# A change to a kernel

A Trainium2 kernel in raw Bass. Each change is traced through the code before it is run; then its result is given, and at the end why.

## The inputs

From the reference program:

~~~python
kernel_name = 'mk_decoder_preln_d2_seqx_r8_9543f6'
~~~

The reference program's inputs, by name, type and shape:

~~~text
x: float32 [8, 128, 256]
ctx_2048: float32 [8, 128, 256]
itok_BxS_0_1023: int32 [8, 128]
L0_attn_w_query: float32 [256, 2048]
L0_attn_wkv_a: float32 [256, 128]
L0_attn_wkv_b: float32 [64, 3072]
L0_attn_kv_norm_w: float32 [64]
L0_attn_out_proj_w: float32 [2048, 256]
L0_xattn_W_kvc: float32 [256, 64]
L0_xattn_W_dq: float32 [256, 96]
L0_xattn_W_uq: float32 [96, 2048]
L0_xattn_W_qr: float32 [96, 1024]
L0_xattn_W_uk: float32 [64, 2048]
L0_xattn_W_kr: float32 [64, 64]
L0_xattn_W_uv: float32 [64, 2048]
L0_xattn_W_o: float32 [2048, 256]
L0_ffn_gate_w: float32 [32, 256]
L0_ffn_gate_b: float32 [32]
L0_ffn_w_gate: float32 [32, 256, 128]
L0_ffn_b_gate: float32 [32, 128]
L0_ffn_w_up: float32 [32, 256, 128]
L0_ffn_b_up: float32 [32, 128]
L0_ffn_w_down: float32 [32, 128, 256]
L0_ffn_b_down: float32 [32, 256]
L1_attn_norm_w: float32 [256]
L1_attn_in_proj_w: float32 [1024, 256]
L1_attn_conv_w: float32 [512, 1, 4]
L1_attn_conv_b: float32 [512]
L1_attn_x_proj_w: float32 [33, 512]
L1_attn_dt_w: float32 [512, 1]
L1_attn_dt_b: float32 [512]
L1_attn_A_log: float32 [512, 16]
L1_attn_D_param: float32 [512]
L1_attn_out_proj_w: float32 [256, 512]
L1_xattn_w: float32 [256]
L1_xattn_u: float32 [256]
L1_ffn_w1: float32 [1024, 256]
L1_ffn_w2: float32 [256, 1024]
~~~

## The kernel

This version passes the check below. Parts that the changes do not touch are left out, as marked.

~~~python
import concourse.bass as bass
from concourse import mybir
from contextlib import ExitStack
fp32 = mybir.dt.float32
bf16 = mybir.dt.bfloat16
i32 = mybir.dt.int32
u32 = mybir.dt.uint32
ALU = mybir.AluOpType
ACT = mybir.ActivationFunctionType
AX = mybir.AxisListType
P = 128
NB = 8
D = 256
DC = D // P
# ... lines 15 to 23 left out
I = 128
# ... lines 25 to 38 left out
        self.eng, self.sem, self.base, self.n = eng, sem, 0, 0
# ... lines 40 to 48 left out
        self.before, self.per = self.n, per
# ... lines 50 to 53 left out
def decoder(nc, a, out):
    ctx = ExitStack()
    with ctx:
# ... lines 57 to 60 left out
        ps = ctx.enter_context(nc.psum_tensor("ps", [P, 8, 512], fp32))
# ... lines 62 to 76 left out
        ident = view(at, P); at += P
# ... lines 78 to 87 left out
        stats = view(at, NB * 6, "p (b k) -> p b k", b=NB); at += NB * 6
# ... lines 89 to 91 left out
        rstd, both = scales[:, 0], scales[:, 1]
# ... lines 93 to 137 left out
        class Norm:
            def __init__(self, tag, parts=((0, NB),), banks=(0, 1)):
                self.parts, self.banks = parts, banks
                self.stats_in = sem(tag + "_stats_in")
# ... lines 142 to 146 left out
            def dve_stats(self, eng, b):
                eng.bn_stats(stats[:, b, :], x[:, b, :]).then_inc(self.stats_in, 1)
            def dve_variance(self, eng, k=0):
                eng.wait_ge(self.stats_in, self.parts[k][1])
                for b in range(*self.parts[k]):
                    eng.bn_aggr(mv[:, b, :], stats[:, b, :]).then_inc(self.var_ready, 1)
            def dve_begin(self, eng, k):
                for b in range(*self.parts[k]):
                    self.dve_stats(eng, b)
# ... lines 156 to 162 left out
            def dve(self, eng, begun=False):
                if not begun:
                    for b in range(NB):
                        self.dve_stats(eng, b)
# ... lines 167 to 169 left out
            def pool_half(self, eng, k):
                first, end = self.parts[k]
                some = slice(first, end)
                eng.wait_ge(self.var_ready, end)
                eng.tensor_scalar(var_eps[:, some], mv[:, some, 1], LN_EPS, None, ALU.add).then_inc(self.rstd_ready, 1)
                eng.wait_ge(self.rstd_ready, 2 * k + 1)
                eng.tensor_tensor(rstd[:, some], var_eps[:, some], neg_half.to_broadcast([P, end - first]),
# ... lines 177 to 180 left out
            def pool_inverse_rms(self, eng, k, step, ms, dst):
# ... lines 182 to 187 left out
                eng.tensor_scalar(ms[:, some], ms[:, some], 1e-24 / D, None, ALU.max).then_inc(step, 1)
# ... lines 189 to 191 left out
            def pe(self, eng, tiles=(0, NB)):
                for b in range(*tiles):
# ... lines 194 to 196 left out
                    for c in range(DC):
                        at = (b % 2) * D + c * P
                        t = eng.transpose(ps[:, self.banks[(b // 2) % 2], at:at + P], h[:, b, c * P:(c + 1) * P], ident)
                    if b % 2:
                        t.then_inc(self.hT_done, 1)
            def act(self, eng, scale=None, pairs=(0, NB // 2), into=None):
                for k in range(*pairs):
                    eng.wait_ge(self.hT_done, k + 1)
                    src = ps[:, self.banks[k % 2], :].rearrange("p (b c t) -> p c b t", b=2, c=DC)
                    dst = hT[:, :, k * D:(k + 1) * D].rearrange("p c (b t) -> p c b t", b=2)
                    if into:
                        for c in range(DC):
                            t = eng.activation(into[c][:, 2 * k:2 * k + 2, 1:], src[:, c], ACT.Copy)
                        t.then_inc(self.hT_ready, 1)
                    elif scale is None:
                        eng.activation(dst, src, ACT.Copy).then_inc(self.hT_ready, 1)
                    else:
                        for c in range(DC):
                            t = eng.activation(dst[:, c], src[:, c], ACT.Copy, scale=scale[:, c:c + 1])
# ... lines 216 to 240 left out
        def pe_key_tokens(eng, L, K, bank, latents):
            eng.wait_ge(K.latent, latents)
            eng.wait_ge(K.rotated, 2)
            for b in range(NB):
                t = eng.transpose(ps[:, bank, b * R:(b + 1) * R], L["key"][0:R, 0, b * P:(b + 1) * P], ident[0:R, 0:R])
# ... lines 246 to 265 left out
        def act_key_latent(eng, L, K, half):
            eng.wait_ge(K.raw, half + 1)
            raw = ps[0:R, K.banks[half], :]
            eng.activation(L["key"][0:R, 0, half_of[half]], raw, ACT.Copy).then_inc(K.latent, 1)
            eng.activation(L["key"][R:P, 1, half_of[half]], raw, ACT.Copy).then_inc(K.latent, 1)
# ... lines 271 to 277 left out
        def act_key_place(eng, L, K, half, latent=False):
            ts = half_of[half]
            eng.wait_ge(K.rotated, half + 1)
            eng.activation(L["key"][0:R, 1, ts], L["key"][R:P, 0, ts], ACT.Copy).then_inc(K.placed, 1)
            if latent:
                eng.wait_ge(K.latent, half + 1)
                eng.activation(L["key"][R:P, 1, ts], L["key"][0:R, 0, ts], ACT.Copy).then_inc(K.placed, 1)
        def act_key_tokens(eng, L, K, bank):
            eng.wait_ge(K.tok_done, 1)
            eng.activation(L["kvn"], ps[:, bank, :].rearrange("p (b r) -> p b r", b=NB), ACT.Copy).then_inc(K.tok, 1)
# ... lines 288 to 307 left out
        def pe_vo(eng, name, m, bank):
            for pair in range(2):
                for e in range(2):
                    head = 4 * m + 2 * pair + e
                    t = eng.matmul(ps[e * R:(e + 1) * R, bank, pair * D:(pair + 1) * D],
# ... lines 313 to 316 left out
        with nc.Block() as block:
# ... lines 318 to 347 left out
            def _(eng):
                eng.memset(ident, 0.0).then_inc(s_const, 1)
# ... lines 350 to 353 left out
                eng.affine_select(out=ident, in_=ident, compare_op=ALU.not_equal, fill=1.0, base=0,
# ... lines 355 to 364 left out
                eng.tensor_copy(ident_b, ident).then_inc(s_const, 1)
# ... lines 366 to 404 left out
            def _(eng):
                for half in range(2):
                    act_key_latent(eng, LX, keysX, half)
                def absorbed(c):
                    eng.wait_ge(absA_done, c + 1)
                    dst = LA["wq"][:, c].rearrange("p (q e) m -> p q (e m)", e=2)
                    for e in range(2):
                        eng.activation(dst[:, :, 192 * e:192 * e + R], ps[:, 2 + e, :].rearrange("p (q r) -> p q r", r=R),
                                       ACT.Copy).then_inc(absA_ready, 1)
# ... lines 414 to 424 left out
                for g in range(2):
                    eng.wait_ge(absX_done, g + 1)
                    for e in range(2):
                        dst = LX["wq"][0:QC, 0, 8 * g:8 * g + 8].rearrange("p (q e) m -> p q (e m)", e=2)
                        src = ps[0:QC, ABSX_BANK[g], :].rearrange("p (q e r) -> p q e r", q=4, e=2)
                        t = eng.activation(dst[:, :, 192 * e:192 * e + R], src[:, :, e], ACT.Copy)
                    t.then_inc(absX_ready, 1)
                for n in (0, 2):
                    dst, src = vo_pair("A", n, VO_BANK[n])
                    eng.wait_ge(vo_done, n + 1)
                    eng.activation(dst, src, ACT.Copy).then_inc(vo_out["act"], 1)
# ... lines 436 to 523 left out
        hd = nc.dram_tensor("tokens", (T, D), fp32).ap()
        ys = nc.dram_tensor("expert_out", (RUNS * P, D), fp32).ap()
        wdn = view(A0, 8192, "p (e m) -> p e m", e=E)
        bias_gu = view(A0 + 10240, 2 * E, "p (e k) -> p e k", k=2)
        bias_dn = view(A0 + 10304, D)
# ... lines 529 to 534 left out
        stats_in, var_ready, eps_ready, rstd_ready = sem("stats_in"), sem("var_ready"), sem("eps_ready"), sem("rstd_ready")
# ... lines 536 to 540 left out
        with nc.Block() as block:
# ... lines 542 to 558 left out
            def _(eng):
# ... lines 560 to 581 left out
                def turn_probs(i):
# ... lines 583 to 585 left out
                    for j in range(GH):
                        t = eng.transpose(ps[:, 4, j * P:(j + 1) * P], pr[:, i % 3, j, :], ident)
# ... lines 588 to 597 left out
                def output(i):
# ... lines 599 to 602 left out
                    for j in range(GH // 2):
                        t = eng.matmul(ps[:, BANK_O[name], 0:D], uT[:, i % 2, j, :],
# ... lines 605 to 607 left out
                def turn_norm(name, b, i):
# ... lines 609 to 613 left out
                    for c in range(DC):
                        t = eng.transpose(ps[:, 4, c * P:(c + 1) * P], h[:, b, c * P:(c + 1) * P], ident)
# ... lines 616 to 664 left out
            def _(eng):
# ... lines 666 to 695 left out
                def residual(name, b):
                    n = end_no[name, b]
                    eng.wait_ge(o_done, last_of[name, b] + 1)
                    eng.tensor_tensor(x[:, b], x[:, b], ps[:, BANK_O[name], 0:D], ALU.add).then_inc(res_ready, 1)
                    eng.wait_ge(res_ready, n + 1)
                    eng.bn_stats(stats[:, b, :], x[:, b, :]).then_inc(stats_in, 1)
                    eng.wait_ge(stats_in, n + 1)
                    eng.bn_aggr(mv[:, b, :], stats[:, b, :]).then_inc(var_ready, 1)
# ... lines 704 to 748 left out
            def _(eng):
# ... lines 750 to 759 left out
                def probs(i):
# ... lines 761 to 763 left out
                    eng.activation(prT[:, i % 2].rearrange("p a e t -> p (a e t)"), ps[:, 4, :],
                                   ACT.Copy).then_inc(prT_ready, 1)
                def mixed(i):
# ... lines 767 to 769 left out
                    eng.activation(uT[:, i % 2], ps[:, 5, 0:2 * P].rearrange("p (a s) -> p a s", a=2),
                                   ACT.Copy).then_inc(uT_ready, 1)
                for t in range(SPAN + 1):
# ... lines 773 to 776 left out
                    if t < 4:
                        dst, src = vo_pair("X", t, BANK_O["X"])
                        eng.wait_ge(voX_done, t + 1)
                        eng.activation(dst, src, ACT.Copy).then_inc(voX_out, 1)
                    if t in turn_at:
                        name, b = turn_at[t]
                        eng.wait_ge(hT_done, end_no[name, b] + 1)
                        eng.activation(hT[:, :, b * P:(b + 1) * P], ps[:, 4, 0:D].rearrange("p (c t) -> p c t", c=DC),
                                       ACT.Copy).then_inc(hT_ready, 1)
                    if t in after_at:
                        name, b = after_at[t]
                        if name == "A":
                            eng.wait_ge(small_done, end_no[name, b] + 1)
                            eng.activation(LX["qc"][0:QC, b * P:(b + 1) * P], ps[0:QC, 4, 0:P], ACT.Copy).then_inc(small_ready, 1)
# ... lines 791 to 856 left out
        with nc.Block() as block:
# ... lines 858 to 909 left out
            def _(eng):
# ... lines 911 to 913 left out
                for k in range(2):
                    ns = slice(HM * k, HM * (k + 1))
                    eng.wait_ge(blk_ready, k + 1)
                    eng.activation(id_blk[:, 0, ns], at_blk[:, ns], ACT.Copy, scale=iotaT).then_inc(id_ready, 1)
                    for b in range(NB // 2 * k, NB // 2 * (k + 1)):
                        ns = slice(b * TOPK, (b + 1) * TOPK)
                        eng.activation(id_blk[:, 1, ns], at_blk[:, ns], ACT.Copy, scale=float(b)).then_inc(id_ready, 1)
            @block.tensor
            def _(eng):
# ... lines 923 to 931 left out
                eng.matmul(ps[0:1, 7, 0:NBLK], owner, ident[:, 0:NBLK], start=True, stop=True).then_inc(map_done, 1)
# ... lines 933 to 959 left out
        with nc.Block() as block:
# ... lines 961 to 985 left out
            def _(eng):
                def turn(s):
# ... lines 988 to 991 left out
                    for c in range(DC):
                        t = eng.transpose(ps[:, d, c * P:(c + 1) * P], xin[:, u, c * P:(c + 1) * P], ident)
# ... lines 994 to 1007 left out
                def down(s):
# ... lines 1009 to 1013 left out
                    eng.matmul(ps[:, 6 + d, 0:D], act_[:, d], wdn[:, bass.ds(e, 1), :].rearrange("p a m -> p (a m)"),
# ... lines 1015 to 1021 left out
                for g in range(2):
                    t = eng.transpose(ps[:, 4, g * P:(g + 1) * P],
                                      spread[:, 4 * g:4 * g + 4].rearrange("p b e -> p (b e)"), ident)
# ... lines 1025 to 1037 left out
            def _(eng):
                def tokens(s):
# ... lines 1040 to 1043 left out
                    eng.activation(xinT[:, d], ps[:, d, 0:D].rearrange("p (c t) -> p c t", c=DC),
                                   ACT.Copy).then_inc(xT_ready, 1)
# ... lines 1046 to 1051 left out
                def rows(s):
# ... lines 1053 to 1056 left out
                    eng.activation(yout[:, u], ps[:, 6 + s % 2, 0:D], ACT.Copy).then_inc(y_ready, 1)
                e_a = eng.alloc_register("e_a")
                def up_weights(s):
# ... lines 1060 to 1063 left out
                    eng.activation(wcur[:, s % 2, :, I:2 * I],
                                   wgu[:, :, bass.ds(e, 1), I:2 * I].rearrange("p c a m -> p c (a m)"),
                                   ACT.Copy).then_inc(wu_ready, 1)
# ... lines 1067 to 1073 left out
                eng.activation(weightT, ps[:, 4, 0:2 * P].rearrange("p (g t) -> p g t", g=2), ACT.Copy).then_inc(wT_ready, 1)
# ... lines 1075 to 1141 left out
        HALVES = ((0, NB // 2), (NB // 2, NB))
# ... lines 1143 to 1237 left out
        def out_project(eng, b, tiles):
            for c in tiles:
                t = eng.matmul(ps[:, OUT_BANK[b], 0:D], yg[:, c, b * P:(b + 1) * P], w_out[:, c, :],
                               start=c == 0, stop=c == CT - 1)
            return t
        with nc.Block() as block:
# ... lines 1244 to 1256 left out
            def _(eng):
# ... lines 1258 to 1277 left out
                for b in range(NB):
                    rows = slice((b % 4) * E, (b % 4 + 1) * E)
                    t = eng.matmul(ps[:, b, 0:D], weightT[rows, b // 4], bias_dn[rows],
# ... lines 1281 to 1310 left out
                for b in range(NB):
                    t = eng.transpose(ps[:, 7, b * E:(b + 1) * E], bcf[2 * E:3 * E, b * P:(b + 1) * P],
                                      ident[2 * E:3 * E, 2 * E:3 * E])
                t.then_inc(btok_done, 1)
                def turn_dtu(c):
# ... lines 1316 to 1322 left out
                    for b in range(NB):
                        at = (b % 4) * P
                        t = eng.transpose(ps[:, r + b // 4, at:at + P], dtu[:, c, b * P:(b + 1) * P], ident)
                    t.then_inc(dtuT_done, 1)
                def dBu_in(s):
# ... lines 1328 to 1337 left out
                    for b in range(NB):
                        at = (b % 4) * P
                        t = eng.transpose(psD[d][:, b // 4, at:at + P], sT[:, j % 2, b, k * P:(k + 1) * P], ident)
# ... lines 1341 to 1349 left out
                def y_sum(s):
# ... lines 1351 to 1357 left out
                    for r in range(2):
                        t = eng.matmul(ps[:, 2 * k + r, :], ident, half(hC[s % 4], r), start=False, stop=n == ST - 1)
# ... lines 1360 to 1384 left out
            def _(eng):
                eng.wait_ge(id3_ready, 1)
                eng.activation(sel[0:3 * E], id3[0:3 * E].unsqueeze(2).to_broadcast([3 * E, E, P]), ACT.Copy).then_inc(sel_ready, 1)
# ... lines 1388 to 1393 left out
                for j in range(KCONV):
                    eng.activation(diagW[:, j], ident, ACT.Copy, scale=cw[:, w0 + j:w0 + j + 1]).then_inc(diag_in, 1)
                for c in range(CT):
                    eng.activation(diagD[:, c], ident, ACT.Copy, scale=Dp[:, c:c + 1]).then_inc(diag_in, 1)
                def xi(n, k):
# ... lines 1399 to 1404 left out
                    eng.activation(padded[m][:, k * HB:(k + 1) * HB, PAD:], ps[:, XI_BANK[k][m], :].rearrange(tq, b=HB),
                                   ACT.Copy).then_inc(xi_ready, 1)
# ... lines 1407 to 1415 left out
                def bc_rows(k):
                    eng.wait_ge(proj_done, k + 1)
                    eng.activation(half(bcf[0:3 * E + 1], k), ps[0:3 * E + 1, PROJ_BANK[k], :],
                                   ACT.Copy).then_inc(bcf_ready, 1)
# ... lines 1420 to 1462 left out
                def turned_dtu(c):
                    r = 2 * (c % 2)
                    eng.wait_ge(dtuT_done, c + 1)
                    eng.activation(dtuT[:, :, c, :], ps[:, r:r + 2, :].rearrange("p k (b m) -> p (k b) m", b=4),
                                   ACT.Copy).then_inc(dtuT_ready, 1)
# ... lines 1468 to 1478 left out
                def scaled(i, first, end):
# ... lines 1480 to 1489 left out
                    for b in range(first, end):
                        eng.activation(sT[:, j % 2, b, :], dtuT[:, b, 2 * cp:2 * cp + 2, :].rearrange("p c m -> p (c m)"),
                                       ACT.Copy, scale=B_tok[:, b, n:n + 1]).then_inc(sT_ready, 1)
# ... lines 1493 to 1505 left out
            def _(eng):
                ch, cs = Chain(eng, s_comb), Chain(eng, s_scale)
                cv = Chain(eng, s_conv)
                def combine(b):
# ... lines 1510 to 1518 left out
                    normS.dve_stats(eng, b)
# ... lines 1520 to 1541 left out
                eng.tensor_reduce(id3[0:3 * E], ident[0:3 * E, 0:3 * E].rearrange("p (m n) -> p n m", m=3), AX.X,
# ... lines 1543 to 1547 left out
                for k in range(NB // 2):
                    eng.wait_ge(bias_done, k + 1)
                    two = x[:, 2 * k:2 * k + 2]
                    ch.mark(eng.tensor_tensor(two, two, ps[:, 2 * k:2 * k + 2, 0:D], ALU.add))
                ch.wait()
                eng.wait_ge(wsum_done, 1)
                eng.tensor_scalar(wcl, ps[:, 3, 300:302], 1.0 / (D * INNER), 1e-5, ALU.mult, ALU.max).then_inc(wcl_ready, 1)
# ... lines 1555 to 1612 left out
                        dt_and_dtu(3)
                    if s == 2 * ST - 1:
                        eng.wait_ge(dtu_ready, CT)
                    if s in (2 * ST + 1, 2 * ST + 2):
                        gate(s - 2 * ST - 1)
                eng.wait_ge(h_ready, SLOTS)
                eng.wait_ge(c_in[3], 16 * (2 * ST // 4))
                eng.wait_ge(y_done, SLOTS - 4)
                eng.tensor_tensor(hC[3], hst[3], Csb[3], ALU.mult).then_inc(hC_last, 1)
                eng.wait_ge(hC_last, 1)
                gate(2)
                gate(3)
            @block.gpsimd
            def _(eng):
                for b in range(NB):
                    if b >= 4:
                        eng.wait_ge(combined, b - 3)
                    for k in range(TOPK):
                        n = b * TOPK + k
                        eng.indirect_dma_start(ring[:, b % 4, k], None, ys,
                                               bass.IndirectOffsetOnAxis(ap=slot_i[:, n:n + 1].bitcast(u32), axis=0)
                                               ).then_inc(gathered[b % 4][k], 16)
                for u in range(4):
                    eng.memset(dA[u].rearrange(t8, b=NB)[:, :, 0:1], 0.0).then_inc(dA_zero, 1)
                some = slice(*HALVES[1])
                eng.wait_ge(roots_in, 2)
                eng.tensor_tensor(scales[:, :, some], roots[:, :, some],
                                  neg_half.unsqueeze(1).to_broadcast([P, 2, NB // 2]), ALU.pow).then_inc(roots_ready, 1)
                sp = Chain(eng, s_split)
                def split(k):
                    full, lo, hi, mid = (half(v, k) for v in (bcf, bct, bc3, bc3))
                    eng.wait_ge(bcf_ready, k + 1)
                    sp.link(eng.tensor_copy(hi[0:3 * E], full[0:3 * E]))
                    sp.link(eng.tensor_tensor(full[0:2 * E], full[0:2 * E], hi[0:2 * E], ALU.subtract))
                    sp.mark(eng.tensor_copy(mid[E:2 * E], full[E:2 * E]))
                    sp.link(eng.tensor_copy(lo[0:E], full[0:E]))
                    sp.link(eng.tensor_tensor(full[0:E], full[0:E], lo[0:E], ALU.subtract))
                    eng.tensor_copy(hi[0:E], full[0:E]).then_inc(bc3_ready, 1)
                eng.wait_ge(normS.h_ready, NB)
                eng.tensor_tensor(mean_rstd, mv[:, :, 0], rstd, ALU.mult).then_inc(res_step, 1)
                eng.wait_ge(res_step, 1)
                eng.tensor_scalar(rstd, rstd, 1.0, None, ALU.add).then_inc(res_step, 1)
                eng.wait_ge(res_step, 2)
                for b in range(NB):
                    eng.tensor_scalar(x[:, b, :], x[:, b, :], rstd[:, b:b + 1], mean_rstd[:, b:b + 1], ALU.mult,
                                      ALU.subtract)
                split(0)
                split(1)
                for s in range(SLOTS - 1):
                    i = state(s)
                    eng.wait_ge(h_ready, s + 1)
                    eng.wait_ge(c_in[i % 4], 16 * (i // 4 + 1))
                    if s >= 4:
                        eng.wait_ge(y_done, s - 3)
                    eng.tensor_tensor(hC[s % 4], hst[s % 4], Csb[i % 4], ALU.mult).then_inc(hC_ready, 1)
        o = W0
        vT = view(o, 2048, "p (c t) -> p c t", c=DC); o += 2048
        wkv_u = view(o, 2); o += 2
        wkv_w = view(o, 2); o += 2
        names = ("wp", "op", "sv", "sn", "zv", "zn", "ev", "tmp", "qp", "pp", "den", "num")
        W = {}
        for k, n in enumerate(names):
            W[n] = []
            for c in range(DC):
                if o + T + 8 > W0 + 16384 and o < W0 + 20480:
                    o = W0 + 20480
                W[n].append(view(o, T + 8)); o += T + 8
        assert o <= 51104, o
        op_done, op_ready = sem("out_proj_done"), sem("out_proj_added")
        normW = Norm("nW", parts=HALVES)
        normF = Norm("nF", parts=HALVES)
        kT_done, edges, o_ready = sem("wkv_kT"), sem("wkv_edges"), sem("wkv_max")
        s_ready, z_ready2 = sem("wkv_s"), sem("wkv_z")
        relu_step = sem("wkv_relu")
        a2_ready, e2_ready, a1_ready, e1_ready = sem("wkv_a2"), sem("wkv_e2"), sem("wkv_a1"), sem("wkv_e1")
        ev_ready, tmp_ready, s_w = sem("wkv_ev"), sem("wkv_e1v"), sem("wkv_step")
        den_ready, num_ready, ln_ready, inv_ready = sem("den_ready"), sem("num_ready"), sem("ln_ready"), sem("inv_ready")
        yw_ready, yT_done, xw_ready = sem("wkv_y"), sem("wkv_T_done"), sem("wkv_added")
        BIG = 1.0e38
        tb = "p (b t) -> p b t"
# ... lines 1693 to 1698 stand in the diff
        g1 = view(o, 2048, "p (d f) -> p d f", d=2); o += 2048
        g2 = view(o, 2048, "p (d f) -> p d f", d=2); o += 2048
        gq = view(o, 1024, "p (d f) -> p d f", dt=bf16, d=2); o += 1024
        gqT = view(o, 1024, "p (d k t) -> p d k t", dt=bf16, d=2, k=IC); o += 1024
        tv = view(o, 64, "p (n b) -> p n b", b=NB); o += 64
        hn = view(o, 2048, "p (b f) -> p b f", b=NB); o += 2048
        ss1, am1, r1, sc1, f1 = (tv[:, k] for k in range(5))
        tv2 = view(o, 64, "p (n b) -> p n b", b=NB); o += 64
        ss2, am2, r2, sc2, f2 = (tv2[:, k] for k in range(5))
        s_f = sem("ffn_step")
        r1_ready, hq_ready = sem("r1_ready"), sem("hq_ready")
        hqT_done, hqT_ready, up_done = sem("hqT_done"), sem("hqT_ready"), sem("up_done")
        g1_ready, g2_ready, ss2_ready, r2_ready, gq_ready = (sem("g1_ready"), sem("g2_ready"), sem("ss2_ready"),
                                                             sem("r2_ready"), sem("gq_ready"))
        gqT_done, gqT_ready, down_done, x_ready, stored = (sem("gqT_done"), sem("gqT_ready"), sem("down_done"),
                                                           sem("x_ready"), sem("out_stored"))
        TURNS = (((0, 2), psb[:, 0, 0:512]), ((2, 6), psb[:, 1, 0:1024]), ((6, 8), psb[:, 0, 512:1024]))
        LAST_BANK = (6, 0)
        def quant_scales(eng, ch, am, r, sc, f, w_clip):
            ch.link(eng.tensor_tensor(f, am, r, ALU.mult))
            ch.link(eng.tensor_scalar(f, f, 1e-5, 1.0 / 127.0, ALU.max, ALU.mult))
            ch.link(eng.reciprocal(sc, f))
            ch.link(eng.tensor_scalar(f, f, w_clip, None, ALU.mult))
        def quantise(eng, ch, dst, src, tmp, r, sc):
            ch.link(eng.tensor_scalar(tmp, src, r, sc, ALU.mult, ALU.mult))
            ch.link(eng.tensor_scalar(tmp, tmp, MAGIC, MAGIC + 127.0, ALU.add, ALU.min))
            return eng.tensor_scalar(dst, tmp, -MAGIC, -128.0, ALU.add, ALU.max)
        with nc.Block() as block:
            @block.sync
            def _(eng):
                load(eng, "uw", wkv_u, a["W_u"])
                load(eng, "uw", wkv_w, a["W_w"])
                load(eng, "vT", vT, a["ctxT"])
                for b in range(NB):
                    eng.wait_ge(x_ready, b + 1)
                    eng.dma_start(out[:, b], x[:, b]).then_inc(stored, 16)
                eng.wait_ge(stored, 16 * NB)
            @block.tensor
            def _(eng):
                for b in range(NB):
                    out_project(eng, b, range(2 if b < 4 else 0, CT)).then_inc(op_done, 1)
                for b in range(NB):
                    eng.wait_ge(normW.h_ready, b + 1)
                    for c in range(DC):
                        at = (b % 4) * P
# ... lines 1744 to 1756 stand in the diff
                    if k == 2:
                        eng.wait_ge(hqT_ready, 1)
                    for b in range(first, end):
                        for c in range(DC):
                            at = (b - first) * D + c * P
                            t = eng.transpose(bank[:, at:at + P], hq[:, b, c * P:(c + 1) * P], ident_b)
                    t.then_inc(hqT_done, 1)
                def up_(b):
                    d = b % 2
                    eng.wait_ge(hqT_ready, 1 + (b >= 2) + (b >= 6))
                    if b >= 2:
                        eng.wait_ge(g1_ready, b - 1)
                    for half in range(2):
                        for k in range(DC):
                            t = eng.matmul(ps[:, 2 + 2 * d + half, :], hqT[:, b, k], w1q[:, k, half * 512:(half + 1) * 512],
                                           start=k == 0, stop=k == DC - 1)
                    t.then_inc(up_done, 1)
                def down(b):
                    d = b % 2
                    eng.wait_ge(gq_ready, b + 1)
                    if b:
                        eng.wait_ge(gqT_ready, b)
                    for k in range(IC):
                        t = eng.transpose(psb[:, 6, k * P:(k + 1) * P], gq[:, d, k * P:(k + 1) * P], ident_b)
                    t.then_inc(gqT_done, 1)
                    eng.wait_ge(gqT_ready, b + 1)
                    if b:
                        eng.wait_ge(x_ready, b)
                    for k in range(IC):
                        t = eng.matmul(ps[:, 7, 0:D], gqT[:, d, k], w2q[:, k, :], start=k == 0, stop=k == IC - 1)
                    t.then_inc(down_done, 1)
                turn(0)
                up_(0)
                turn(1)
                turn(2)
                for b in range(NB):
                    if b + 1 < NB:
                        up_(b + 1)
                    if b:
                        down(b - 1)
                eng.wait_ge(gqT_ready, NB - 1)
                for n in range(2):
                    eng.wait_ge(gq_ready, NB + n)
                    for k in range(4 * n, 4 * n + 4):
                        t = eng.transpose(psb[:, LAST_BANK[n], (k - 4 * n) * P:(k - 4 * n + 1) * P],
                                          gq[:, (NB - 1) % 2, k * P:(k + 1) * P], ident_b)
                    t.then_inc(gqT_done, 1)
                eng.wait_ge(x_ready, NB - 1)
                for n in range(2):
                    eng.wait_ge(gqT_ready, NB + n)
                    for k in range(4 * n, 4 * n + 4):
                        t = eng.matmul(ps[:, 7, 0:D], gqT[:, (NB - 1) % 2, k], w2q[:, k, :], start=k == 0, stop=k == IC - 1)
                t.then_inc(down_done, 1)
            @block.gpsimd
            def _(eng):
                loaded(eng, "uw")
                for c in range(DC):
                    eng.tensor_copy(W["wp"][c][:, 0:T], wkv_w[:, c:c + 1].to_broadcast([P, T])).then_inc(edges, 1)
                for c in range(DC):
                    for n, v in (("sv", -BIG), ("zv", BIG)):
                        eng.memset(W[n][c][:, 0:T].rearrange(tb, b=NB)[:, :, 0:1], v).then_inc(edges, 1)
                    for n in ("qp", "pp"):
                        eng.memset(W[n][c][:, 0:1], 0.0).then_inc(edges, 1)
                eng.wait_ge(edges, DC)
                for c in range(DC):
                    eng.memset(W["wp"][c][:, 0:T].rearrange(tb, b=NB)[:, :, 0:1], -BIG).then_inc(edges, 1)
                normW.pool(eng)
                loaded(eng, "vT")
                for c in range(DC):
                    eng.wait_ge(e2_ready, c + 1)
                    eng.tensor_tensor(W["ev"][c][:, 0:T], W["sv"][c][:, 0:T], vT[:, c], ALU.mult).then_inc(ev_ready, 1)
                    eng.wait_ge(e1_ready, c + 1)
                    eng.tensor_tensor(W["tmp"][c][:, 0:T], W["zn"][c][:, 0:T], vT[:, c], ALU.mult).then_inc(tmp_ready, 1)
                for k in range(len(HALVES)):
                    normF.pool_half(eng, k)
                    normF.pool_inverse_rms(eng, k, r1_ready, ss1, r1)
                for b in range(NB):
                    eng.wait_ge(ss2_ready, b + 1)
                    eng.tensor_scalar(ss2[:, b:b + 1], ss2[:, b:b + 1], 1e-24, 1.0 / INNER, ALU.max, ALU.mult).then_inc(r2_ready, 1)
                    eng.wait_ge(r2_ready, 2 * b + 1)
                    eng.tensor_tensor(r2[:, b:b + 1], ss2[:, b:b + 1], neg_half, ALU.pow).then_inc(r2_ready, 1)
            @block.scalar
            def _(eng):
                for c in range(DC):
                    w = {n: W[n][c][:, 0:T] for n in names}
                    r = 4 * c
                    eng.wait_ge(s_ready, c + 1)
                    eng.wait_ge(edges, 5 * DC)
                    eng.activation(w["sn"], w["sv"], ACT.Relu, scale=-1.0).then_inc(relu_step, 1)
                    eng.wait_ge(relu_step, r + 1)
                    eng.activation(w["sv"], w["sv"], ACT.Relu).then_inc(relu_step, 1)
                    eng.activation(two_banks(A2_BANK[c]), w["sn"], ACT.Exp, scale=-1.0).then_inc(a2_ready, 1)
                    eng.wait_ge(relu_step, r + 2)
                    eng.activation(w["sv"], w["sv"], ACT.Exp, scale=-1.0).then_inc(e2_ready, 1)
                    eng.wait_ge(z_ready2, c + 1)
                    eng.activation(w["zn"], w["zv"], ACT.Relu, scale=-1.0).then_inc(relu_step, 1)
                    eng.wait_ge(relu_step, r + 3)
                    eng.activation(w["zv"], w["zv"], ACT.Relu).then_inc(relu_step, 1)
                    eng.activation(w["zn"], w["zn"], ACT.Exp, scale=-1.0).then_inc(e1_ready, 1)
                    eng.wait_ge(relu_step, r + 4)
                    if c:
                        eng.wait_ge(z_ready2, DC)
                    eng.activation(two_banks(A1_BANK[c]), w["zv"], ACT.Exp, scale=-1.0).then_inc(a1_ready, 1)
                for c in range(DC):
                    w = {n: W[n][c][:, 0:T] for n in names}
                    eng.wait_ge(den_ready, c + 1)
# ... lines 1863 to 1868 stand in the diff
                    eng.activation(hqT[:, first:end], bank.rearrange("p (b k t) -> p b k t", k=DC, t=P),
                                   ACT.Copy).then_inc(hqT_ready, 1)
                def inner_turned(b):
                    eng.wait_ge(gqT_done, b + 1)
                    if b >= 2:
                        eng.wait_ge(down_done, b - 1)
                    eng.activation(gqT[:, b % 2], psb[:, 6, :].rearrange("p (k t) -> p k t", k=IC),
                                   ACT.Copy).then_inc(gqT_ready, 1)
                turned(0)
                for b in range(NB):
                    d = b % 2
                    eng.wait_ge(up_done, b + 1)
                    eng.activation(g1[:, d], ps[:, 2 + 2 * d:4 + 2 * d, :].rearrange("p k m -> p (k m)"), ACT.Gelu,
                                   scale=f1[:, b:b + 1]).then_inc(g1_ready, 1)
                    eng.wait_ge(g1_ready, b + 1)
                    if b >= 2:
                        eng.wait_ge(gq_ready, b - 1)
                    eng.activation(g2[:, d], g1[:, d], ACT.Gelu).then_inc(g2_ready, 1)
                    eng.wait_ge(g2_ready, b + 1)
                    eng.activation(g1[:, d], g2[:, d], ACT.Square, accum_out=ss2[:, b:b + 1]).then_inc(ss2_ready, 1)
                    if b < 2:
                        turned(b + 1)
                    if b:
                        inner_turned(b - 1)
                for n in range(2):
                    eng.wait_ge(gqT_done, NB + n)
                    eng.activation(gqT[:, (NB - 1) % 2, 4 * n:4 * n + 4],
                                   psb[:, LAST_BANK[n], 0:512].rearrange("p (k t) -> p k t", k=4),
                                   ACT.Copy).then_inc(gqT_ready, 1)
            @block.vector
            def _(eng):
                ch = Chain(eng, s_w)
                for b in range(NB + 1):
                    if b < NB:
                        eng.wait_ge(op_done, b + 1)
                        eng.tensor_tensor(x[:, b], x[:, b], ps[:, OUT_BANK[b], 0:D], ALU.add).then_inc(op_ready, 1)
                    if b:
                        eng.wait_ge(op_ready, b)
                        normW.dve_stats(eng, b - 1)
                    if b == NB // 2:
                        normW.dve_variance(eng, 0)
                normW.dve_variance(eng, 1)
                normW.dve(eng, True)
                eng.wait_ge(kT_done, NB)
                eng.wait_ge(edges, 6 * DC)
                for c in range(DC):
                    w = {n: W[n][c][:, 0:T] for n in names}
                    b3 = {n: w[n].rearrange(tb, b=NB) for n in ("sv", "zv", "op")}
                    k = two_banks(K_BANK[c])
                    k3 = k.rearrange(tb, b=NB)
                    u_, w_ = wkv_u[:, c:c + 1], wkv_w[:, c:c + 1]
                    eng.tensor_tensor_scan(w["op"], w["wp"], k, -BIG, ALU.add, ALU.max).then_inc(o_ready, 1)
                    eng.wait_ge(o_ready, c + 1)
                    eng.scalar_tensor_tensor(b3["sv"][:, :, 1:], b3["op"][:, :, 0:P - 1], w_, k3[:, :, 1:], ALU.add,
                                             ALU.subtract).then_inc(s_ready, 1)
                    eng.scalar_tensor_tensor(b3["zv"][:, :, 1:], k3[:, :, 1:], u_, b3["op"][:, :, 0:P - 1], ALU.add,
                                             ALU.subtract).then_inc(z_ready2, 1)
                for c in range(DC):
                    w = {n: W[n][c][:, 0:T] for n in names}
                    a2, a1 = two_banks(A2_BANK[c]), two_banks(A1_BANK[c])
                    eng.wait_ge(a2_ready, c + 1)
                    eng.wait_ge(e2_ready, c + 1)
                    ch.mark(eng.tensor_tensor_scan(W["qp"][c][:, 1:T + 1], a2, w["sv"], 0.0, ALU.mult, ALU.add))
                    eng.wait_ge(ev_ready, c + 1)
                    ch.link(eng.tensor_tensor_scan(W["pp"][c][:, 1:T + 1], a2, w["ev"], 0.0, ALU.mult, ALU.add))
                    eng.wait_ge(a1_ready, c + 1)
                    eng.wait_ge(e1_ready, c + 1)
                    ch.link(eng.tensor_tensor(a2, a1, w["qp"], ALU.mult))
                    eng.tensor_tensor(w["den"], a2, w["zn"], ALU.add).then_inc(den_ready, 1)
                    ch.link(eng.tensor_tensor(a1, a1, w["pp"], ALU.mult))
                    eng.wait_ge(tmp_ready, c + 1)
                    eng.tensor_tensor(w["num"], a1, w["tmp"], ALU.add).then_inc(num_ready, 1)
                for c in range(DC):
                    w = {n: W[n][c][:, 0:T] for n in names}
                    r0, t0 = w["sn"], w["zv"]
                    eng.wait_ge(inv_ready, c + 1)
                    ch.link(eng.tensor_tensor(t0, w["den"], r0, ALU.mult))
# ... lines 1946 to 1959 stand in the diff
                def hidden(first, end):
                    for b in range(first, end):
                        cf.mark(eng.tensor_scalar(hn[:, b], h[:, b], r1[:, b:b + 1], sc1[:, b:b + 1], ALU.mult, ALU.mult))
                    cf.wait()
                    some = slice(first, end)
                    cf.link(eng.tensor_scalar(hn[:, some], hn[:, some], MAGIC, MAGIC + 127.0, ALU.add, ALU.min))
                    eng.tensor_scalar(hq[:, some], hn[:, some], -MAGIC, -128.0, ALU.add,
# ... lines 1967 to 1972 stand in the diff
                    eng.wait_ge(r1_ready, 4 * k + 4)
                    quant_scales(eng, cf, am1[:, some], r1[:, some], sc1[:, some], f1[:, some], wcl[:, 0:1])
                    if k == 0:
                        hidden(0, 2)
                hidden(2, NB)
                for b in range(NB):
                    d = b % 2
                    one = slice(b, b + 1)
                    eng.wait_ge(g2_ready, b + 1)
                    cf.link(eng.tensor_reduce(am2[:, one], g2[:, d], AX.X, ALU.max, apply_absolute_value=True))
                    eng.wait_ge(r2_ready, 2 * b + 2)
                    quant_scales(eng, cf, am2[:, one], r2[:, one], sc2[:, one], f2[:, one], wcl[:, 1:2])
                    if b >= 2:
                        eng.wait_ge(gqT_done, b - 1)
                    if b < NB - 1:
                        quantise(eng, cf, gq[:, d], g2[:, d], g2[:, d], r2[:, one], sc2[:, one]).then_inc(gq_ready, 1)
                    else:
                        for piece in (slice(0, 512), slice(512, 1024)):
                            quantise(eng, cf, gq[:, d, piece], g2[:, d, piece], g2[:, d, piece], r2[:, one],
                                     sc2[:, one]).then_inc(gq_ready, 1)
                    if b:
                        eng.wait_ge(down_done, b)
                        eng.scalar_tensor_tensor(x[:, b - 1], ps[:, 7, 0:D], f2[:, b - 1:b], x[:, b - 1], ALU.mult,
                                                 ALU.add).then_inc(x_ready, 1)
                eng.wait_ge(down_done, NB)
                eng.scalar_tensor_tensor(x[:, NB - 1], ps[:, 7, 0:D], f2[:, NB - 1:NB], x[:, NB - 1], ALU.mult,
                                         ALU.add).then_inc(x_ready, 1)
def kernel(**inputs):
    import numpy as np
    import concourse.bacc as _bacc
    from concourse import mybir as _mybir
    from concourse.bass_utils import run_bass_kernel_spmd as _run
    g = {k: np.asarray(v) for k, v in inputs.items()}
    arrays = {}
    def put(name, v):
        arrays[name] = np.ascontiguousarray(v)
    def chunked(w, parts=P):
        return w.reshape(-1, parts, w.shape[-1]).transpose(1, 0, 2)
    pos = np.arange(P, dtype=np.float32)
    fA = (1.0 / np.float32(10000.0) ** (np.arange(0, R, 2, dtype=np.float32) / np.float32(R))).astype(np.float32)
    fX = (1.0 / np.float32(10000.0) ** (np.arange(R // 2, dtype=np.float32) / np.float32(R // 2))).astype(np.float32)
    idx = np.arange(R) // 2
    paired = np.arange(R).reshape(2, R // 2).T.ravel()
    sign = np.where(np.arange(R) % 2 == 0, -1.0, 1.0)
    for name, f in (("A", fA), ("X", fX)):
        ang = (pos[None, :] * f[idx][:, None]).astype(np.float32).astype(np.float64)
        c, s = np.cos(ang).astype(np.float32), (np.sin(ang) * sign[:, None]).astype(np.float32)
        one = np.ones_like(c)
        put("cos" + name, np.stack([np.concatenate([one, c]), np.concatenate([c, one])], 1))
        put("sin" + name, np.concatenate([s, s]))
    put("x", g["x"].transpose(1, 0, 2))
    put("ctxT", chunked(g["ctx_2048"].reshape(T, D).T))
    put("seg", g["itok_BxS_0_1023"].T)
    wq = g["L0_attn_w_query"].reshape(D, H, 2, R)
    put("A_qnT", wq[:, :, 0].reshape(D, H // 2, 2, R).transpose(2, 3, 1, 0).reshape(P, H // 2, D))
    pe = wq[:, :, 1].reshape(DC, P, H, R).transpose(1, 0, 2, 3)
    put("A_qr", pe.reshape(P, DC, H // 2, 2 * R))
    wkvb = g["L0_attn_wkv_b"].reshape(R, H, R + VH)
    put("A_kbT", wkvb[:, :, :R].reshape(R, H // 2, 2, R).transpose(2, 3, 1, 0).reshape(P, H // 2, R))
    put("A_vT", wkvb[:, :, R:].transpose(2, 1, 0))
    put("A_o", g["L0_attn_out_proj_w"].reshape(H, VH, D).transpose(1, 0, 2))
    kva = chunked(g["L0_attn_wkv_a"])
    put("A_wkv", kva)
    put("A_norm", np.concatenate([g["L0_attn_kv_norm_w"]] * 2).reshape(P, 1))
    put("X_kvcT", g["L0_xattn_W_kvc"].T)
    put("X_kr", g["L0_xattn_W_kr"][:, paired])
    put("X_kvc", chunked(g["L0_xattn_W_kvc"]))
    put("X_uqT", g["L0_xattn_W_uq"].reshape(QC, H, VH).transpose(2, 1, 0))
    put("X_ukT", g["L0_xattn_W_uk"].reshape(R, H, VH).transpose(2, 1, 0))
    put("X_vT", g["L0_xattn_W_uv"].reshape(R, H, VH).transpose(2, 1, 0))
    put("X_o", g["L0_xattn_W_o"].reshape(H, VH, D).transpose(1, 0, 2))
    qr = g["L0_xattn_W_qr"].reshape(QC, H, R)[..., paired]
    put("X_qr", qr.reshape(QC, H // 2, 2 * R))
    put("X_dq", chunked(g["L0_xattn_W_dq"]))
    gu = np.concatenate([g["L0_ffn_w_gate"], g["L0_ffn_w_up"]], -1)
    put("E_gu", gu.reshape(E, DC, P, 2 * I).transpose(2, 1, 0, 3))
    put("E_dn", g["L0_ffn_w_down"].transpose(1, 0, 2))
    put("E_gate", chunked(g["L0_ffn_gate_w"].T))
    put("E_gate_b", np.tile(g["L0_ffn_gate_b"].reshape(1, E), (P, 1)))
    put("E_bias", np.stack([g["L0_ffn_b_gate"].T, g["L0_ffn_b_up"].T], -1))
# ... lines 2053 to 2069 left out
    out = nc.dram_tensor("out_x", (P, NB, D), fp32, kind="ExternalOutput").ap()
# ... lines 2071 to 2073 left out
~~~

## The check

Each version is built for the chip and then run in the instruction-level simulator with its race detector on. The run must end, and the outputs must be finite and agree with the reference within bounds. A version can fail by a data race, a semaphore race, a deadlock, NaN or inf, wrong values, a read of memory that it has not written, or a refusal by the build. The simulator fills memory that was never written with NaN and refuses most reads of bytes that still belong to an earlier tile.

## Change 1, to the kernel above

~~~diff
--- before.py
+++ after.py
@@ -1693,6 +1693,7 @@
         def two_banks(r):
             return ps[:, r:r + 2, :].rearrange("p k m -> p (k m)")
         K_BANK, A2_BANK, A1_BANK = (0, 2), (4, 0), (6, 2)
+        Y_BANK = (4, 5, 6, 7, 0, 1, 2, 3)
         o = W0
         hq = view(o, 1024, "p (b f) -> p b f", dt=bf16, b=NB); o += 1024
         hqT = view(o, 1024, "p (b k t) -> p b k t", dt=bf16, b=NB, k=DC); o += 1024
@@ -1744,13 +1745,16 @@
                         t = eng.transpose(ps[:, K_BANK[c] + b // 4, at:at + P], h[:, b, c * P:(c + 1) * P], ident)
                     t.then_inc(kT_done, 1)
                 for b in range(NB):
-                    if b == 0:
-                        eng.wait_ge(yw_ready, DC)
-                    if b >= 4:
-                        eng.wait_ge(xw_ready, b - 3)
-                    for c in range(DC):
-                        t = eng.transpose(ps[:, 4 + b % 4, c * P:(c + 1) * P], W["num"][c][:, b * P:(b + 1) * P], ident)
-                    t.then_inc(yT_done, 1)
+                    if b % 4 == 0:
+                        eng.wait_ge(num_ready, b // 4 + 1)
+                    eng.matmul(ps[:, Y_BANK[b], 0:D], ident, x[:, b], start=True, stop=False)
+                for c in range(DC):
+                    eng.wait_ge(yw_ready, c + 1)
+                    for b in range(NB):
+                        t = eng.matmul(ps[:, Y_BANK[b], c * P:(c + 1) * P], W["num"][c][:, b * P:(b + 1) * P], ident,
+                                       start=False, stop=c == DC - 1)
+                        if c == DC - 1:
+                            t.then_inc(yT_done, 1)
                 def turn(k):
                     (first, end), bank = TURNS[k]
                     eng.wait_ge(hq_ready, end)
@@ -1863,6 +1867,9 @@
                     eng.activation(w["sn"], w["den"], ACT.Ln).then_inc(ln_ready, 1)
                     eng.wait_ge(ln_ready, c + 1)
                     eng.activation(w["sn"], w["sn"], ACT.Exp, scale=-1.0).then_inc(inv_ready, 1)
+                for b in range(NB):
+                    eng.wait_ge(normF.stats_in, b + 1)
+                    eng.activation(x[:, b], ps[:, Y_BANK[b], 0:D], ACT.Copy).then_inc(xw_ready, 1)
                 def turned(k):
                     (first, end), bank = TURNS[k]
                     eng.wait_ge(hqT_done, k + 1)
@@ -1946,14 +1953,10 @@
                     ch.link(eng.scalar_tensor_tensor(t0, t0, -2.0, r0, ALU.add, ALU.mult))
                     eng.wait_ge(num_ready, c + 1)
                     eng.scalar_tensor_tensor(w["num"], t0, -1.0, w["num"], ALU.mult, ALU.mult).then_inc(yw_ready, 1)
-                for b in range(NB + 1):
-                    if b < NB:
-                        eng.wait_ge(yT_done, b + 1)
-                        eng.tensor_tensor(x[:, b], x[:, b], ps[:, 4 + b % 4, 0:D], ALU.add).then_inc(xw_ready, 1)
-                    if b:
-                        eng.wait_ge(xw_ready, b)
-                        normF.dve_stats(eng, b - 1)
-                    if b == NB // 2:
+                for b in range(NB):
+                    eng.wait_ge(yT_done, b + 1)
+                    eng.bn_stats(stats[:, b, :], ps[:, Y_BANK[b], 0:D]).then_inc(normF.stats_in, 1)
+                    if b == NB // 2 - 1:
                         normF.dve_variance(eng, 0)
                 normF.dve_variance(eng, 1)
                 cf = Chain(eng, s_f)
@@ -1967,6 +1970,7 @@
                                       ALU.max).then_inc(hq_ready, end - first)
                 for k, (first, end) in enumerate(HALVES):
                     some = slice(first, end)
+                    eng.wait_ge(xw_ready, end)
                     normF.dve_end(eng, k)
                     eng.wait_ge(normF.h_ready, end)
                     cf.link(eng.tensor_reduce(am1[:, some], h[:, some], AX.X, ALU.max, apply_absolute_value=True))
~~~

### Trace

1. Diff, in order.
 - Adds `Y_BANK = (4, 5, 6, 7, 0, 1, 2, 3)`, one PSUM bank per token block.
 - PE: the eight pairs of transposes into banks 4 to 7 become eight `ident` by `x[:, b]` matmuls with `start=True`, then sixteen accumulating matmuls of `W["num"]`. It waits on `num_ready` and `yw_ready`, not on `xw_ready`.
 - ACT: a new loop copies `ps[:, Y_BANK[b], 0:D]` into `x[:, b]`, waiting on `normF.stats_in` and incrementing `xw_ready`.
 - DVE: the residual add goes, and `bn_stats` reads PSUM directly.
 - DVE: adds `eng.wait_ge(xw_ready, end)` before `normF.dve_end(eng, k)`.

2. Arithmetic of the PE group. The first matmul is `ident.T @ x[:, b]`, which is x, [128, 256] fp32, 1024 bytes of one 2 KiB bank. The next is `num.T @ ident` with lhsT [channels, tokens], so tokens land on partitions and channels c*128 to c*128+127 in columns. Per block, c=0 adds at columns 0:128 and c=1 at 128:256. By the Trainium skill's PSUM page, the first matmul clears the bank's bits and sets those of its 256 columns, so both later writes add. Each bank holds a single group, so no other `start` clears its bits. The sum equals the old x + yT. `stop` is set only at c=1; the same page says that flag has no observable effect. The values are right.

3. Are the banks free when the identity matmuls start? b=0..3 use banks 4 to 7 after `num_ready` >= 1. For c=0, `A2_BANK` gives 4,5 and `A1_BANK` gives 6,7. Their last DVE reads are `den` from a2 and `num` from a1, and `num` carries the increment. `den` has no wait of its own here, but it stands ahead of `num` on the same queue, with a linked operation between; the skill gives VectorE as strict FIFO, and a held link lies between them. b=4..7 use banks 0 to 3 after `num_ready` >= 2, which is after a2 and a1 of c=1 (banks 0,1 and 2,3) were read. Banks 0 to 3 as K were consumed by the scans before that. This start is ordered.

4. Inputs. `x[:, b]` was last written by the DVE add with `op_ready`, far ahead of `num_ready`. `W["num"][0]` is rewritten in place with `yw_ready` going to 1, and `W["num"][1]` with it going to 2; PE waits for 1 then 2. Both inputs have a writer and a wait.

5. Counts. `yT_done` rises once per b, at c=1 only: 1 at b=0, 5 at b=4, 8 at b=7. DVE waits for b+1, then `bn_stats` makes `normF.stats_in` b+1. At b=3, `dve_variance(eng, 0)` waits for 4; after b=7 the second waits for 8. ACT waits for b+1 and makes `xw_ready` b+1. DVE waits for 4 and 8. Each semaphore has one incrementing engine, and every threshold is reached.

6. Deadlock? PE waits on DVE's `num_ready` and `yw_ready`; DVE reaches both from ACT's `inv_ready`, which precedes the new ACT loop. DVE then waits for PE's `yT_done`, ACT for DVE's `stats_in`, DVE for ACT's `xw_ready`. ACT's `turned(0)` comes after its eight copies. No cycle appears.

7. Write of `x[:, b]` by ACT against PE's read of it: PE's final matmul of block b follows the identity matmul on the in-order matmul queue, then `yT_done`, `bn_stats`, `stats_in`, ACT. Ordered. Against DVE's `dve_end`: half 0 waits for 4 copies, half 1 for 8. The later residual adds on DVE come after both. The body of `dve_end` is left out; its x reads follow the wait in any case.

8. Bank sharing between DVE and ACT: when ACT reads bank `Y_BANK[b]`, DVE has finished it and is in another. `bn_stats` has a single fp32 PSUM input, an access VectorE is allowed, and ACT may read PSUM and write SBUF.

9. Who next writes the eight banks? `turn(0)` uses `TURNS[0]`, that is `psb[:, 0, 0:512]`: bf16, 1024 bytes at the start of bank 0. `Y_BANK[4]` is also bank 0, and ACT reads bytes 0 to 1023 of it in the copy for b=4. Does anything make `turn(0)` wait for that copy? Its only wait is `eng.wait_ge(hq_ready, end)` with end=2; the `hqT_ready` wait applies only at `k == 2`.

10. Following `hq_ready` back. It becomes 2 in `hidden(0, 2)`, issued on DVE under `if k == 0`, before the k=1 iteration. Up to there DVE has waited for `xw_ready` >= 4, `normF.h_ready` >= 4 and `r1_ready` >= 4. `xw_ready` >= 4 covers ACT copies b=0..3, from banks 4 to 7. The fifth copy makes the value 5, and the wait for 8 comes at k=1. `r1_ready` comes from Pool after half 0's statistics; the printed Pool lines wait on no ACT copy. `stats_in` reaching 8 only releases ACT, and does not show that ACT has read.

11. Could ACT's program order supply it? PE would have to wait on an ACT semaphore incremented after copy b=4. `hqT_ready` is such a one, but PE first waits for it in `up_(0)`, after `turn(0)` has written. Hence `up_(0)` into banks 2,3 is ordered behind all eight copies, and so is `turn(1)` into bank 1, which follows `up_(0)`. Bank 0 alone is left uncovered. In the previous version banks 4 to 7 held these sums and DVE read them, so DVE's own order ahead of `hq_ready` covered `turn(0)`; that cover went with the move to ACT and bank 0.

12. Effect: PE transposes for block 0 may write bank 0 while or before ACT copies block 4's residual sum. In practice DVE needs several operations after `xw_ready` 4, so values may often survive, but no semaphore orders write after read. The bytes are the same 1024 on all 128 partitions.

13. Weighing: arithmetic, counts and progress hold, and the other banks are ordered. The unordered pair is ACT's read of `ps[:, 0, 0:D]` at b=4 against PE's write in `turn(0)`. A detector that goes by ordering should report it on any schedule. The forecast is a data race on PSUM bank 0.

Verdict before the run: it fails with a data race (chance of passing: 9 in 100).

### Result

The version failed with a data race.

~~~text
PsumBankConflict: PSUM bank conflict (core 0): PE WRITE(ps) and the earlier Activation READ(ps) both use PSUM bank 0, partitions 0-31, and nothing orders them: the earlier instruction is Activation instruction #1069 and engine PE is only synchronized with Activation instructions through #1068.
Prior Instruction I-14040 : ACT Activation wait:S[nF_stats_in]>=5 out=[dt.float32@arena_set+1024:[[53200, 128], [1, 256]]] in=[dt.float32@ps_set:[[4096, 128], [1, 256]], 0, 1, 0] func=ActivationFunctionType.Copy  update:S[wkv_added]++1
Current Instruction I-13676 :  PE Matmult wait:S[hq_ready]>=2 out=[dt.bfloat16@ps_set:[[8192, 128], [1, 128]]] in=[dt.bfloat16@arena_set+17408:[[106400, 128], [1, 128]], dt.bfloat16@arena_set+18432:[[106400, 128], [1, 128]]] start_tensor_calc=True stop_tensor_calc=True is_transpose=True tile_size=(128, 128) tile_position=(0, 0) 
~~~

## Trying a fix

Step 10 found this fault. Activation instruction #1069, with `nF_stats_in` >= 5, is the copy for b=4; PE, waiting for `hq_ready` >= 2, is covered only through #1068. PE must wait for the fifth `xw_ready` before `turn(0)`; step 11 orders the later writes.

~~~diff
--- before.py
+++ after.py
@@ -1790,4 +1790,5 @@
                         t = eng.matmul(ps[:, 7, 0:D], gqT[:, d, k], w2q[:, k, :], start=k == 0, stop=k == IC - 1)
                     t.then_inc(down_done, 1)
+                eng.wait_ge(xw_ready, 5)
                 turn(0)
                 up_(0)
~~~

The fifth `xw_ready` increment completes with ACT's read of `Y_BANK[4]`, bank 0, so the transposes follow it. That copy needs only `yT_done` >= 5 and then `normF.stats_in` >= 5, both produced from PE work issued before `turn(0)`, so no cycle arises. All increments come from ACT in order, and later ones follow the five counted. The remaining risk is a hidden fault in a left-out part, such as a further reader of `x`, which seems small. Chance of passing: 90 in 100.

The patched version passed the check.

The pass confirms that waiting for the fifth copy closes the race and causes no deadlock; the patched version was not run on a chip. The patch cures the fault and gives up only the overlap of `turn(0)` with the fifth copy; the first four already came before `hq_ready` >= 2. A DVE wait for `xw_ready` >= 5 before `hidden(0, 2)` could also serve, but was not run. The forecast's "both produced from PE work" is loose: DVE's `bn_stats` increments `normF.stats_in`, after PE's `yT_done`.

## Why change 1 failed

The deciding rule, from the Trainium skill's PSUM page, is that two engines' accesses to one bank and quadrant must be ordered. Before the change, DVE read these sums from banks 4 to 7, and bank 0's earlier readers were DVE instructions ahead of `hq_ready`. By that page an overlap on a chip raises `PSUM_COLLISION` and can return wrong data; whether the two would overlap in time was not run.

The trace in hindsight. The forecast was right, by the right cause. Steps 9 to 11 decided it. Step 6 is inexact where it says that DVE reaches both semaphores from ACT's `inv_ready`: only `yw_ready` follows that wait, while both `num_ready` increments are issued before DVE first waits for `inv_ready`; the finding of no cycle stands. Step 12 is incomplete in "PE transposes for block 0": `TURNS[0]` covers blocks 0 and 1, so four 128-column bf16 transposes fill the 1024 bytes. Step 11 is wrong in its reason for the old order: `turn(0)` writes bank 0, so the old sums in banks 4 to 7 needed no cover from it. Step 3 names only the scans as readers of K, but the two `scalar_tensor_tensor` operations read `k3` too; they also stand ahead of `num_ready` on DVE's queue. Step 3's "a held link lies between them" rests on the left-out `Chain` code, and step 7 leaves the body of `dve_end` open. Step 12's "may often survive" is a guess, not run. The patched version's pass bears out, in the simulator, the counts, the accumulation and the absence of a cycle.

To carry over. When a PSUM read moves to another engine or another bank, take the next writer of that bank and check that its waits, direct or through other engines, cover the last read of that bank, counting the semaphore values.
